# A change to a kernel

A Trainium2 kernel in raw Bass. Each change is traced through the code before it is run; then its result is given, and at the end why.

## The inputs

From the reference program:

~~~python
kernel_name = 'mk_decoder_postln_d2_seqx_r8_21abf2'
~~~

The reference program's inputs, by name, type and shape:

~~~text
x: float32 [2, 512, 128]
ctx_768: float32 [2, 77, 96]
mask_1x1xSxS2_bk0: bool [1, 1, 512, 77]
L0_attn_ln_g: float32 [128]
L0_attn_ln_b: float32 [128]
L0_attn_Wq: float32 [128, 128]
L0_attn_bq: float32 [128]
L0_attn_Wk: float32 [128, 128]
L0_attn_bk: float32 [128]
L0_attn_Wv: float32 [128, 128]
L0_attn_bv: float32 [128]
L0_attn_Wo: float32 [128, 128]
L0_attn_bo: float32 [128]
L0_xattn_ln_gamma: float32 [128]
L0_xattn_ln_beta: float32 [128]
L0_xattn_Wq: float32 [128, 1024]
L0_xattn_Wkv: float32 [96, 2048]
L0_xattn_Wo: float32 [1024, 128]
L0_xattn_bo: float32 [128]
L0_ffn_shared_w1: float32 [512, 128]
L0_ffn_shared_b1: float32 [512]
L0_ffn_shared_w2: float32 [128, 512]
L0_ffn_shared_b2: float32 [128]
L0_ffn_router_w: float32 [8, 128]
L0_ffn_router_b: float32 [8]
L0_ffn_spec_w1: float32 [8, 512, 128]
L0_ffn_spec_b1: float32 [8, 512]
L0_ffn_spec_w2: float32 [8, 128, 512]
L0_ffn_spec_b2: float32 [8, 128]
L1_attn_ln_w: float32 [128]
L1_attn_ln_b: float32 [128]
L1_attn_Wq: float32 [128, 128]
L1_attn_Wk: float32 [128, 128]
L1_attn_Wv: float32 [128, 256]
L1_attn_Wb: float32 [128, 4]
L1_attn_o_norm_w: float32 [64]
L1_attn_Wo: float32 [256, 128]
L1_xattn_Wq: float32 [128, 128]
L1_xattn_bq: float32 [128]
L1_xattn_Wk: float32 [96, 128]
L1_xattn_bk: float32 [128]
L1_xattn_Wv: float32 [96, 128]
L1_xattn_bv: float32 [128]
L1_xattn_Wo: float32 [128, 128]
L1_xattn_bo: float32 [128]
L1_xattn_ln_gamma: float32 [128]
L1_xattn_ln_beta: float32 [128]
L1_ffn_gate_w: float32 [8, 128]
L1_ffn_expert_gate: float32 [8, 352, 128]
L1_ffn_expert_up: float32 [8, 352, 128]
L1_ffn_expert_down: float32 [8, 128, 352]
L1_ffn_shared_gate: float32 [352, 128]
L1_ffn_shared_up: float32 [352, 128]
L1_ffn_shared_down: float32 [128, 352]
~~~

## The kernel

This version passes the check below. Parts that the changes do not touch are left out, as marked.

~~~python
import numpy as np
import concourse.bass as bass
from concourse import mybir
from contextlib import ExitStack
FP = mybir.dt.float32
U32 = mybir.dt.uint32
I32 = mybir.dt.int32
U8 = mybir.dt.uint8
F16 = mybir.dt.float16
ALU = mybir.AluOpType
ACT = mybir.ActivationFunctionType
AX = mybir.AxisListType
P = 128
B, S, D = 2, 512, 128
HT = S // P
NT = B * HT
CTX, CD = 77, 96
# ... lines 18 to 20 left out
NE = E + 1
# ... lines 22 to 24 left out
F1C = [(0, 128), (128, 128), (256, 96)]
GH, GK, GV = 4, 32, 64
CH = 32
NC = S // CH
NM = HT * GH
EH = 16
EP = EH * CTX
EK = (EP + P - 1) // P
# ... lines 33 to 40 left out
ROFF = {}
_o = 0
for _n, _w in ROWS:
    ROFF[_n] = (_o, _w)
    _o += _w
RTOT = _o
# ... lines 47 to 54 left out
def program(nc, a):
    ctx = ExitStack()
    with ctx:
# ... lines 58 to 61 left out
        ps = ctx.enter_context(nc.psum_tensor("ps", [P, 8, 512], FP))
        tabs = sb("tabs", [P, TTOT])
        cols = sb("cols", [P, len(COLS)])
        rows = sb("rows", [P, RTOT])
        spread = sb("spread", [CTX, EK * P])
        ctxT = sb("ctxT", [CD, B * CTX])
# ... lines 68 to 73 left out
        w1f = sb("w1f", [P, NE * F0])
# ... lines 75 to 82 left out
        we = sb("we", [P, 2, 128])
        wekv = sb("wekv", [CD, 256])
        def tab(n):
            return tabs[:, TOFF[n][0]:TOFF[n][0] + TOFF[n][1]]
# ... lines 87 to 90 left out
        ident = tab("ident")
        z = sb("z", [P, NT, D])
        xT = sb("xT", [P, B * S])
        res = sb("res", [P, NT, D])
        pre = sb("pre", [P, NT, D])
        bn6 = sb("bn6", [P, NT, 6])
        bn2 = sb("bn2", [P, NT, 2])
        rt = sb("rt", [P, 3, 64])
        arena = sb("arena", [P, ARENA])
        hid = sb("hid", [P, 2, 4, 512])
# ... lines 101 to 131 left out
        d_qk = cut(2, HT, 8, GK)
        d_r = cut(2, HT, GH, GV + GK)
        d_u = cut(2, HT, GH, GV)
        d_w = cut(2, HT, GH * GK)
        d_S = cut(NC, 2, GV)
        d_P = cut(2 * NM, CH)
        pbd = cut(2 * NM, 128)
# ... lines 139 to 144 left out
        mbd = w1f[:, 0:2 * NM * 128].rearrange("p (m j) -> p m j", j=128)
# ... lines 146 to 159 stand in the diff
        f_dn = arena[:, FD:FW].bitcast(F16).rearrange("p (s e f) -> p s e f", s=2, e=NE)
        xs, hp = [], []
# ... lines 162 to 178 left out
        def s(name):
            if name not in sems:
                sems[name] = sem(name)
            return sems[name]
        LOADS = [("x", res[:, :, :], a["x"].rearrange("(t p) d -> p t d", p=P)),
# ... lines 184 to 199 left out
                 ("spread", spread[:, :], a["spread"])]
        def need(eng, *names):
# ... lines 202 to 207 stand in the diff
            return slice(half * S, half * S + S)
        def til(half):
            return slice(half * HT, half * HT + HT)
# ... lines 211 to 233 left out
        def r_e(half):
            return sm[:, 160 + 32 * half:192 + 32 * half].rearrange("p (t e) -> p t e", e=E)
# ... lines 236 to 252 left out
        def _(pool):
# ... lines 254 to 256 left out
            def split(n):
# ... lines 258 to 263 left out
                nc.gpsimd.tensor_tensor(dst[:, 1], stage, dst[:, 0], ALU.subtract).then_inc(s("w_split"), 1)
            split(0)
            split(1)
            for t in range(NT):
                pool.wait_ge(s("b_max"), t + 1)
                nc.gpsimd.tensor_tensor(
# ... lines 270 to 272 left out
                    ALU.subtract).then_inc(s("b_sub"), 1)
# ... lines 274 to 278 left out
            nc.gpsimd.memset(inv_x[:, 0:CH * CH:CH + 1], 1.0).then_inc(s("d_zero"), 1)
            nc.gpsimd.memset(w2f[:, 0:2 * NM * 128], 0.0)
            nc.gpsimd.memset(pbd, 0.0)
            nc.gpsimd.memset(d_S[:, 0, :, :], 0.0).then_inc(s("d_zero"), 1)
            pool.wait_ge(s("d_zero"), 3)
            pool.wait_ge(s("d_pt"), 1)
            for c in range(4):
                q = slice(CH * c, CH * c + CH)
                ins = nc.gpsimd.tensor_tensor(pbd[q, :, q], d_P[q, :, :],
# ... lines 288 to 301 stand in the diff
                turn(A, half, "a_g", "a_b")
# ... lines 303 to 355 left out
            def split_x(which, half):
                use = (F, H)[which]
                turn(use, half)
                act.wait_ge(s("xT_ready"), nth(use, half))
                if which:
                    act.wait_ge(s("w_split"), 12)
                nc.scalar.activation(xs[which][:, half, 0, :], xT[:, tok(half)], ACT.Copy, scale=XS).then_inc(
                    s("x_high"), 1)
            def r_exp(which, half):
                act.wait_ge(s("r_shift"), 2 * which + half + 1)
                nc.scalar.activation(r_e(half), r_e(half), ACT.Exp).then_inc(s("r_exp"), 1)
            split_x(0, 0)
            r_exp(0, 0)
            for half in range(2):
                for e in range(NE):
# ... lines 371 to 376 left out
                    for c in range(C0 + 1):
# ... lines 378 to 384 left out
                        if c >= 1:
# ... lines 386 to 392 stand in the diff
                        turn(G, 0, "d_g", "d_b")
# ... lines 394 to 397 left out
            for half in range(2):
# ... lines 399 to 401 left out
                for t in range(HT):
                    act.wait_ge(s("d_qkv"), HT * half + t + 1)
                    nc.scalar.activation(hid[:, half, t, :], ps[:, 4 * half + t, :], ACT.Silu).then_inc(
# ... lines 405 to 408 left out
            for half in range(2):
                for w in range(3):
                    act.wait_ge(s("d_turn_ps"), 3 * half + w + 1)
                    nc.scalar.activation(d_T[:, half, w, :], ps[:, 4 * half + w, :], ACT.Copy).then_inc(
                        s("d_turn"), 1)
            act.wait_ge(s("d_ab"), 1)
# ... lines 415 to 420 stand in the diff
                for t in range(HT):
                    nc.scalar.activation(d_u[:, half, t, :, :], uw[:, t, :, 0:GV], ACT.Copy)
                    ins = nc.scalar.activation(d_w[:, half, t, :].rearrange("p (h k) -> p h k", h=GH),
                                               uw[:, t, :, GV:96], ACT.Copy)
                ins.then_inc(s("d_uw"), 1)
# ... lines 426 to 442 stand in the diff
            for i in range(NT + 2):
                if i < NT:
                    act.wait_ge(s("e_sc"), i + 1)
                    act.wait_ge(s("e_scale"), i // HT + 1)
# ... lines 447 to 463 left out
                if 2 <= i:
                    t = i - 2
# ... lines 466 to 476 stand in the diff
                act.wait_ge(s("f_h"), n + 1)
                if g >= 2:
                    act.wait_ge(s("f_y"), g - 1)
                nc.scalar.activation(hp[1][0:w, g % 2, 0, c, :], hid[0:w, g % 2, c, :], ACT.Copy).then_inc(
                    s("f_high"), 1)
            for n in range(6 * NE):
                g, c = divmod(n, 3)
                w = F1C[c][1]
                if g >= 2:
                    act.wait_ge(s("f_low"), n - 5)
                act.wait_ge(s("f_gate_ps"), n + 1)
                nc.scalar.activation(hid[0:w, g % 2, c, :], ps[0:w, 2 * (n % 2), :], ACT.Silu,
# ... lines 489 to 494 stand in the diff
            done = [0]
            def link(ins):
                done[0] += 1
                ins.then_inc(s("dve_chain"), 1)
                dve.wait_ge(s("dve_chain"), done[0])
            def bc(ap, shape):
                return ap.to_broadcast(shape)
            def inv_sqrt(v, y, w):
                link(nc.vector.tensor_scalar(w.bitcast(U32), v.bitcast(U32), 1, None,
                                             ALU.logical_shift_right))
                link(nc.vector.tensor_scalar(y.bitcast(I32), w.bitcast(I32), -1.0, MAGIC, ALU.mult, ALU.add))
                for _ in range(3):
                    link(nc.vector.tensor_tensor(w, y, y, ALU.mult))
                    link(nc.vector.scalar_tensor_tensor(w, w, -0.5, v, ALU.mult, ALU.mult))
                    link(nc.vector.scalar_tensor_tensor(y, w, 1.5, y, ALU.add, ALU.mult))
            def norm(src, dst, half):
                for t in range(HT * half, HT * half + HT):
                    ins = nc.vector.bn_stats(bn6[:, t, :], src[:, t, :])
                link(ins)
                for t in range(HT * half, HT * half + HT):
                    ins = nc.vector.bn_aggr(bn2[:, t, :], bn6[:, t, :])
                link(ins)
                v, w, y = rt[:, 0, 0:HT], rt[:, 1, 0:HT], rt[:, 2, 0:HT]
                link(nc.vector.tensor_scalar(v, bn2[:, til(half), 1], 1e-5, None, ALU.add))
                inv_sqrt(v, y, w)
                for t in range(HT):
                    ins = nc.vector.tensor_scalar(dst[:, HT * half + t, :], src[:, HT * half + t, :],
                                                  bn2[:, HT * half + t, 0:1], y[:, t:t + 1],
                                                  ALU.subtract, ALU.mult)
                return ins
            def rowb(n, k):
                return row(n).unsqueeze(1).to_broadcast([P, k, ROFF[n][1]])
            def shift(which, half, extra):
                L, Ex = r_l(half), r_e(half)
                dve.wait_ge(s("r_logit"), 2 * which + half + 1)
                lp = ps[:, 6 + half, 0:HT * E].rearrange("p (t e) -> p t e", e=E)
                if extra is None:
                    link(nc.vector.tensor_copy(L, lp))
                else:
                    link(nc.vector.tensor_tensor(L, lp, rowb(extra, HT), ALU.add))
                m = sm[:, 300:304]
                link(nc.vector.tensor_reduce(m, L, AX.X, ALU.max))
                nc.vector.tensor_tensor(Ex, L, m.unsqueeze(2).to_broadcast([P, HT, E]),
                                        ALU.subtract).then_inc(s("r_shift"), 1)
            def route(which, half, eps):
                L, Ex, m = r_l(half), r_e(half), sm[:, 300:304]
                dve.wait_ge(s("r_exp"), 2 * which + half + 1)
                link(nc.vector.tensor_reduce(m, Ex, AX.X, ALU.add))
                link(nc.vector.reciprocal(sm[:, 308:312], m))
                link(nc.vector.tensor_tensor(L, Ex, sm[:, 308:312].unsqueeze(2).to_broadcast([P, HT, E]),
                                             ALU.mult))
                top = sm[:, 320:352].rearrange("p (t e) -> p t e", e=E)
                for t in range(HT):
                    ins = nc.vector.max(top[:, t, :], L[:, t, :])
                link(ins)
                for t in range(HT):
                    ins = nc.vector.max_index(idx[:, t, :], top[:, t, :], L[:, t, :])
                link(ins)
                at = sm[:, 352:384].rearrange("p (t e) -> p t e", e=E)
                link(nc.vector.tensor_copy(at, idx[:, :, :]))
                link(nc.vector.tensor_tensor(sm[:, 312:316], top[:, :, 0], top[:, :, 1], ALU.add))
                link(nc.vector.tensor_scalar(sm[:, 312:316], sm[:, 312:316], eps, WS * HS, ALU.add, ALU.mult))
                link(nc.vector.reciprocal(sm[:, 316:320], sm[:, 312:316]))
                link(nc.vector.tensor_tensor(top[:, :, 0:2], top[:, :, 0:2],
                                             sm[:, 316:320].unsqueeze(2).to_broadcast([P, HT, 2]), ALU.mult))
                iota = tab("iota").unsqueeze(1).to_broadcast([P, HT, E])
                hit = [sm[:, 384:416].rearrange("p (t e) -> p t e", e=E),
                       sm[:, 416:448].rearrange("p (t e) -> p t e", e=E)]
                for k in range(2):
                    link(nc.vector.tensor_tensor(hit[k], iota,
                                                 at[:, :, k:k + 1].to_broadcast([P, HT, E]), ALU.is_equal))
                    link(nc.vector.tensor_tensor(hit[k], hit[k],
                                                 top[:, :, k:k + 1].to_broadcast([P, HT, E]), ALU.mult))
                nc.vector.tensor_tensor(comb[:, til(half), :], hit[0], hit[1], ALU.add).then_inc(
                    s("r_comb"), 1)
                dve.wait_ge(s("r_comb"), 2 * which + half + 1)
# ... lines 571 to 587 left out
            for half in range(2):
# ... lines 589 to 591 left out
                nc.vector.scalar_tensor_tensor(a_o[:, tok(half)], a_vs, 0.5, a_th[:, tok(half)],
                                               ALU.mult, ALU.add).then_inc(s("a_o"), 1)
# ... lines 594 to 600 left out
            for half in range(2):
                link(norm(pre, res, half))
                norm(res, z, half).then_inc(s("z_ready"), 1)
                link(nc.vector.tensor_tensor(pre[:, til(half), :], res[:, til(half), :], rowb("x_bo", HT),
                                             ALU.add))
            def low_x(which, half):
                dve.wait_ge(s("x_high"), 2 * which + half + 1)
# ... lines 608 to 613 stand in the diff
                    dve.wait_ge(s("b_sc"), i + 1)
# ... lines 615 to 632 left out
                if 2 <= i < NT + 2:
                    t = i - 2
                    dve.wait_ge(s("b_pv"), t + 1)
                    nc.vector.tensor_tensor(
                        b_o[:, t % 2, :].rearrange("p (h d) -> p h d", d=XD),
                        ps[:, 6:8, :].rearrange("p b (h d) -> p (b h) d", d=XD),
                        rs[t % 3].unsqueeze(2).to_broadcast([P, XH, XD]), ALU.mult).then_inc(s("b_o"), 1)
                if 3 <= i:
# ... lines 641 to 643 left out
                    nc.vector.tensor_tensor(pre[:, t, :], ps[:, ring(n), 0:128], pre[:, t, :],
                                            ALU.add).then_inc(s("b_yadd"), 1)
                    if t % HT == HT - 1:
                        dve.wait_ge(s("b_yadd"), t + 1)
                        half = t // HT
                        if half == 1:
# ... lines 650 to 659 stand in the diff
                    if e == 0:
                        ins = nc.vector.scalar_tensor_tensor(pre[:, t, :], y, 1.0 / (WS * HS), pre[:, t, :],
# ... lines 662 to 666 left out
            def c_low(g):
                for c in range(C0):
                    dve.wait_ge(s("c_high"), C0 * g + c + 1)
                    nc.vector.scalar_tensor_tensor(hp[0][:, g % 2, 1, c, :], hid[:, g % 2, c, :], HS,
                                                   hp[0][:, g % 2, 0, c, :], ALU.mult,
                                                   ALU.subtract).then_inc(s("c_low"), 1)
            route(0, 0, 0.0)
            def twice(half):
# ... lines 675 to 682 stand in the diff
                    if g + 1 < 2 * NE:
                        c_low(g + 1)
                    dve.wait_ge(s("c_y"), g + 1)
                    gather(0, half, e, 4 + g % 2).then_inc(s("c_acc"), 1)
# ... lines 687 to 693 stand in the diff
                    if g == NE + 2:
                        norm(res, z, 0).then_inc(s("z_ready"), 1)
# ... lines 696 to 698 left out
            norm(res, z, 1).then_inc(s("z_ready"), 1)
            twice(1)
            for half in range(2):
# ... lines 702 to 708 left out
                vv, ww, yy = rt[:, 0, 0:32], rt[:, 1, 0:32], rt[:, 2, 0:32]
# ... lines 710 to 722 left out
                nc.vector.tensor_tensor(d_P[:, NM * half:NM * half + NM, :].rearrange("p (t h) k -> p t h k", t=HT),
                                        d_qk[:, half, :, 4:8, :],
                                        b3.unsqueeze(3).to_broadcast([P, HT, GH, GK]), ALU.mult)
# ... lines 726 to 731 stand in the diff
                                ).then_inc(s("d_ab"), 1)
            dve.wait_ge(s("d_ab"), 1)
# ... lines 734 to 740 left out
            for sz in (2, 4, 8, 16):
                g, step = CH // (2 * sz), 2 * sz * (CH + 1)
# ... lines 743 to 776 left out
            ins.then_inc(s("d_ybd"), 1)
            for half in range(2):
                dve.wait_ge(s("d_mt"), half + 1)
                nc.vector.tensor_tensor(mbd[:, NM * half:NM * half + NM, :],
                                        ps[:, 4 * half:4 * half + 4, :].rearrange("p c (t j) -> p (c t) j", j=128),
                                        tab("blk_neg").unsqueeze(1).to_broadcast([P, NM, 128]),
# ... lines 783 to 789 stand in the diff
                dve.wait_ge(s("d_ws"), half + 1)
                nc.vector.tensor_tensor(d_u[:, half, :, :, :], d_u[:, half, :, :, :],
                                        ps[:, 4 * half:4 * half + 4, 0:256].rearrange("p h (t w) -> p t h w", t=HT),
                                        ALU.subtract).then_inc(s("d_u"), 1)
            for half in range(2):
# ... lines 795 to 799 left out
                vv, ww, yy = rt[:, 0, 0:16], rt[:, 1, 0:16], rt[:, 2, 0:16]
# ... lines 801 to 807 left out
                nc.vector.tensor_tensor(
                    o, o, row("d_on").unsqueeze(1).unsqueeze(1).to_broadcast([P, HT, GH, GV]),
                    ALU.mult).then_inc(s("d_on"), 1)
# ... lines 811 to 852 stand in the diff
                link(nc.vector.tensor_scalar(vv, vv, 1e-24, None, ALU.max))
                inv_sqrt(vv, yy, ww)
# ... lines 855 to 860 stand in the diff
                    dve.wait_ge(s("e_pv"), t + 1)
# ... lines 862 to 867 left out
                if 2 <= i:
                    t = i - 2
                    dve.wait_ge(s("e_y"), t + 1)
# ... lines 871 to 902 stand in the diff
                    w = F1C[c][1]
                    dve.wait_ge(s("f_silu"), n + 1)
                    dve.wait_ge(s("f_up_ps"), n + 1)
# ... lines 906 to 916 stand in the diff
            mm = nc.tensor.matmul
# ... lines 918 to 925 stand in the diff
                turn(A, half, z)
            need(pe, "wa")
            for half in range(2):
                pe.wait_ge(s("xT_ready"), nth(A, half))
                for j in range(3):
                    mm(ps[:, 3 * half + j, :], wa[:, j, :], xT[:, tok(half)], start=True, stop=True).then_inc(
                        s("a_qkv_ps"), 1)
            for half in range(2):
                pe.wait_ge(s("a_prod"), half + 1)
                mm(ps[:, 3 * half, :], tab("head8"), a_prod[:, tok(half)], start=True, stop=True).then_inc(
# ... lines 936 to 1034 left out
            def logits(which, half):
                pe.wait_ge(s("xT_ready"), nth(H if which else F, half))
                for t in range(HT):
                    ins = mm(ps[:, 6 + half, E * t:E * t + E],
                             xT[:, S * half + 128 * t:S * half + 128 * t + 128], router[:, which, :],
                             start=True, stop=True)
                ins.then_inc(s("r_logit"), 1)
# ... lines 1042 to 1068 left out
            def d_project(half):
                pe.wait_ge(s("xT_ready"), nth(G, half))
# ... lines 1071 to 1081 left out
                             start=True, stop=True)
                ins.then_inc(s("d_beta_ps"), 1)
# ... lines 1084 to 1096 stand in the diff
                    half = g // NE
# ... lines 1098 to 1109 left out
            d_betas(0)
# ... lines 1111 to 1116 stand in the diff
                    for t in range(HT):
                        src = (d_qk[:, half, t, 4:8, :], d_P[:, NM * half + GH * t:NM * half + GH * t + GH, :], d_qk[:, half, t, 0:4, :])[w]
                        ins = nc.tensor.transpose(ps[:, 4 * half + w, 128 * t:128 * t + 128], src, ident)
# ... lines 1120 to 1125 stand in the diff
                        for c in range(4):
                            n = 128 * t + CH * c
                            ins = mm(ps[CH * c:CH * c + CH, 4 * half + h, 64 * t:64 * t + 64],
# ... lines 1129 to 1136 stand in the diff
                        ins = mm(ps[:, 4 * half + t, 96 * h:96 * h + 96], ybd[:, NM * half + HT * h + t, :],
# ... lines 1138 to 1151 left out
                ins.then_inc(s("d_wT_ps"), 1)
# ... lines 1153 to 1163 stand in the diff
            d_new(0)
            for n in range(NC - 1):
                if n + 1 < NC - 1:
                    d_new(n + 1)
                if n >= 1:
# ... lines 1169 to 1178 stand in the diff
                    for t in range(HT):
                        for c in range(4):
                            n = 128 * t + CH * c
                            ins = mm(ps[CH * c:CH * c + CH, 4 * half + h, GV * t:GV * t + GV],
# ... lines 1183 to 1202 stand in the diff
                for w in range(2):
# ... lines 1204 to 1209 left out
                for t in range(HT):
                    for w in range(2):
                        ins = mm(ps[:, 4 * half + 2, 128 * t:128 * t + 128],
# ... lines 1213 to 1241 stand in the diff
                for t in range(HT):
                    ins = mm(ps[:, 2 * half + 1, 128 * t:128 * t + 128],
                             xT[:, S * half + 128 * t:S * half + 128 * t + 128], we[:, 0, :],
# ... lines 1245 to 1251 stand in the diff
                        pe.wait_ge(s("e_exp"), i)
# ... lines 1253 to 1269 left out
                if 2 <= i:
                    t = i - 2
                    pe.wait_ge(s("e_o"), t + 1)
                    nc.tensor.transpose(ps[:, 6 + t % 2, 256:384], e_o[:, t % 2, :], ident).then_inc(
# ... lines 1274 to 1284 left out
                if 2 <= i:
                    t = i - 2
                    pe.wait_ge(s("e_oT"), t + 1)
# ... lines 1288 to 1296 stand in the diff
                    pe.wait_ge(s("x_low"), 2 + half + 1)
# ... lines 1298 to 1306 left out
            def f_out(g):
                half, e = divmod(g, NE)
                pe.wait_ge(s("f_low"), 3 * (g + 1))
# ... lines 1310 to 1320 left out
            for g in range(2 * NE + 1):
                if g < 2 * NE:
# ... lines 1323 to 1328 stand in the diff
    j = p % CH
# ... lines 1330 to 1338 left out
    vm = (r[:, None] // CTX == h[None, :]) & (r[:, None] < EP)
    t["vmask"] = vm.reshape(EK, P, 144).transpose(1, 0, 2).reshape(P, EK * 144)
    tabs = np.concatenate([np.asarray(t[n], np.float32) for n, _ in TABS], 1)
    spread = (np.arange(CTX)[:, None] == r[None, :] % CTX) & (r[None, :] < EP)
    return tabs, spread.astype(np.float32)
def kernel(**inputs):
# ... lines 1345 to 1347 left out
    tabs, spread = tables()
# ... lines 1349 to 1390 left out
~~~

## The check

Each version is built for the chip and then run in the instruction-level simulator with its race detector on. The run must end, and the outputs must be finite and agree with the reference within bounds. A version can fail by a data race, a semaphore race, a deadlock, NaN or inf, wrong values, a read of memory that it has not written, or a refusal by the build. The simulator fills memory that was never written with NaN and refuses most reads of bytes that still belong to an earlier tile.

## Change 1, to the kernel above

~~~diff
--- before.py
+++ after.py
@@ -146,14 +146,19 @@
         ybd = w2f[:, 0:2 * NM * 128].rearrange("p (m j) -> p m j", j=128)
         d_T = wx[:, 0:3072].rearrange("p (b w n) -> p b w n", b=2, w=3)
         d_wT = wx[:, 3072:4096].rearrange("p (b n) -> p b n", b=2)
-        e_kT = w1f[:, 0:B * EP].rearrange("p (b n) -> p b n", b=B)
+        e_kv = z[0:CTX, :, :].rearrange("p t d -> p (t d)")[:, 0:B * 272].rearrange(
+            "p (b n) -> p b n", b=B)
+        e_k1 = xT[:, 0:B * CTX].rearrange("p (b k) -> p b k", b=B)
+        flat = hid[:, :, :, :].rearrange("p a c n -> p (a c n)")
+        e_sq = flat[0:CTX, 0:B * 128].rearrange("p (b n) -> p b n", b=B)
+        e_kT = flat[:, 0:B * EP].rearrange("p (b n) -> p b n", b=B)
+        e_p = w1f[:, 0:2 * EP].rearrange("p (a n) -> p a n", a=2)
         e_q = w1f[:, B * EP:B * EP + 1024].rearrange("p (b n) -> p b n", b=B)
         e_o = w1f[:, B * EP + 1024:B * EP + 1280].rearrange("p (b n) -> p b n", b=2)
         e_oT = w1f[:, B * EP + 1280:B * EP + 1536].rearrange("p (b n) -> p b n", b=2)
         e_vb = w2f[:, 0:B * EK * 144].rearrange("p (b k n) -> p b k n", b=B, k=EK)
-        e_kv = w1f[0:CTX, B * EP:B * EP + B * 272].rearrange("p (b n) -> p b n", b=B)
-        e_p = hid[:, :, :, :].rearrange("p a c n -> p (a c n)")[:, 0:2 * EP].rearrange("p (a n) -> p a n", a=2)
         e_pT = w2f[:, B * EK * 144:B * EK * 144 + EK * 128].rearrange("p (k n) -> p k n", k=EK)
+        VG = [(b, k, min(k + 3, EK)) for b in range(B) for k in range(0, EK, 3)]
         FD = NE * 2 * F1
         FW = FD + NE * 3 * D
         f_gu = arena[:, 0:FD].bitcast(F16).rearrange("p (s e f) -> p s e f", s=2, e=NE)
@@ -202,6 +207,8 @@
             for n in names:
                 eng.wait_ge(s("in_" + n), 16)
         A, X, F, G, EX, H = range(6)
+        def turn_bank(use, half):
+            return 4 * half + 3 if use == EX else 6 + half
         def nth(use, half):
             return 2 * use + half + 1
         def tok(half):
@@ -288,14 +295,33 @@
                                               tab("low_incl")[q, :].unsqueeze(1).to_broadcast([CH, 2 * NM, CH]),
                                               ALU.mult)
             ins.then_inc(s("d_pbd"), 1)
+            pool.wait_ge(s("e_k1"), 1)
+            pool.wait_ge(s("d_ybd"), 1)
+            pool.wait_ge(s("d_pbd"), 1)
+            for b in range(B):
+                nc.gpsimd.tensor_tensor(e_kT[:, b, :].rearrange("p (h k) -> p h k", k=CTX),
+                                        e_k1[:, b, :].unsqueeze(1).to_broadcast([P, EH, CTX]),
+                                        tab("ehead").unsqueeze(2).to_broadcast([P, EH, CTX]),
+                                        ALU.mult).then_inc(s("e_kT"), 1)
+            vm = tab("vmask").rearrange("p (k n) -> p k n", k=EK)
+            for n, (b, k0, k1) in enumerate(VG):
+                pool.wait_ge(s("e_spread"), n + 1)
+                nc.gpsimd.tensor_tensor(e_vb[:, b, k0:k1, :], e_vb[:, b, k0:k1, :], vm[:, k0:k1, :],
+                                        ALU.mult).then_inc(s("e_vb"), 1)
             for n in range(6, 12):
                 split(n)
+            for n in range(6 * NE):
+                g, c = divmod(n, 3)
+                w = F1C[c][1]
+                pool.wait_ge(s("f_high"), n + 1)
+                nc.gpsimd.tensor_tensor(hp[1][0:w, g % 2, 1, c, :], hid[0:w, g % 2, c, :],
+                                        hp[1][0:w, g % 2, 0, c, :], ALU.subtract).then_inc(s("f_low"), 1)
         @block.scalar
         def _(act):
             def turn(use, half, g=None, b=None):
                 act.wait_ge(s("turned"), nth(use, half))
                 kw = dict(scale=col(g), bias=col(b)) if g else {}
-                nc.scalar.activation(xT[:, tok(half)], ps[:, 6 + half, :], ACT.Identity, **kw).then_inc(
+                nc.scalar.activation(xT[:, tok(half)], ps[:, turn_bank(use, half), :], ACT.Identity, **kw).then_inc(
                     s("xT_ready"), 1)
             need(act, "cols")
             for half in range(2):
@@ -386,7 +412,7 @@
                             act.wait_ge(s("c_h"), C0 * g + c)
                             nc.scalar.activation(hp[0][:, g % 2, 0, c - 1, :], hid[:, g % 2, c - 1, :], ACT.Copy,
                                                  scale=HS).then_inc(s("c_high"), 1)
-                    if g == 0:
+                    if g == 3:
                         split_x(0, 1)
                         r_exp(0, 1)
                     if g == 2 * NE - 3:
@@ -415,6 +441,9 @@
             nc.scalar.activation(d_P.rearrange("p (b t) i -> p b t i", b=8),
                                  ps[:, :, 0:256].rearrange("p b (t w i) -> p b t w i", t=HT, w=2)[:, :, :, 1, :],
                                  ACT.Copy).then_inc(s("d_pt"), 1)
+            act.wait_ge(s("e_kT_ps"), 1)
+            nc.scalar.activation(e_k1, ps[:, 0, 0:B * CTX].rearrange("p (b k) -> p b k", b=B),
+                                 ACT.Copy).then_inc(s("e_k1"), 1)
             for half in range(2):
                 act.wait_ge(s("d_uw_ps"), half + 1)
                 uw = ps[:, 4 * half:4 * half + 4, 0:384].rearrange("p t (h w) -> p t h w", h=GH)
@@ -426,17 +455,18 @@
             for half in range(2):
                 act.wait_ge(s("d_wT_ps"), half + 1)
                 nc.scalar.activation(d_wT[:, half, :], ps[:, 4 * half, :], ACT.Copy).then_inc(s("d_wT"), 1)
+            for n, (b, k0, k1) in enumerate(VG):
+                act.wait_ge(s("e_vb_ps"), n + 1)
+                nc.scalar.activation(e_vb[:, b, k0:k1, :],
+                                     ps[:, 6 + n % 2, 0:144 * (k1 - k0)].rearrange("p (k n) -> p k n", n=144),
+                                     ACT.Copy).then_inc(s("e_spread"), 1)
             for half in range(2):
                 for w in range(2):
                     act.wait_ge(s("d_oT_ps"), 2 * half + w + 1)
                     nc.scalar.activation(d_T[:, half, w, :], ps[:, 4 * half + w, :], ACT.Copy).then_inc(
                         s("d_oT"), 1)
-            for b in range(B):
-                act.wait_ge(s("e_kT_ps"), b + 1)
-                nc.scalar.activation(d_wT[:, b, 0:CTX], ps[:, b, 0:CTX], ACT.Copy).then_inc(s("e_kT1"), 1)
             for half in range(2):
                 turn(EX, half)
-            for half in range(2):
                 act.wait_ge(s("e_q_ps"), half + 1)
                 nc.scalar.activation(e_q[:, half, :], ps[:, 2 * half, :], ACT.Identity,
                                      bias=col("e_bq")).then_inc(s("e_q"), 1)
@@ -466,11 +496,8 @@
                     act.wait_ge(s("e_oT_ps"), t + 1)
                     nc.scalar.activation(e_oT[:, t % 2, :], ps[:, 6 + t % 2, 256:384], ACT.Copy).then_inc(
                         s("e_oT"), 1)
-            for half in range(2):
-                split_x(1, half)
-            for half in range(2):
-                act.wait_ge(s("r_shift"), 2 + half + 1)
-                nc.scalar.activation(r_e(half), r_e(half), ACT.Exp).then_inc(s("r_exp"), 1)
+            split_x(1, 0)
+            r_exp(1, 0)
             def f_high(n):
                 g, c = divmod(n, 3)
                 w = F1C[c][1]
@@ -489,6 +516,9 @@
                                      scale=1.0 / (XS * WS)).then_inc(s("f_silu"), 1)
                 if n >= 1:
                     f_high(n - 1)
+                if n == 3 * 6:
+                    split_x(1, 1)
+                    r_exp(1, 1)
             f_high(6 * NE - 1)
         @block.vector
         def _(dve):
@@ -608,6 +638,11 @@
                 nc.vector.scalar_tensor_tensor(xs[which][:, half, 1, :], xT[:, tok(half)], XS,
                                                xs[which][:, half, 0, :], ALU.mult, ALU.subtract).then_inc(
                     s("x_low"), 1)
+            def to_experts(half):
+                norm(pre, res, half).then_inc(s("z_ready"), 1)
+                dve.wait_ge(s("z_ready"), nth(F, half))
+                link(nc.vector.tensor_tensor(pre[:, til(half), :], res[:, til(half), :],
+                                             rowb("f_b2", HT), ALU.add))
             rs = [sm[:, 48:64], sm[:, 448:464], sm[:, 464:480]]
             for i in range(NI):
                 if i < NT:
@@ -650,10 +685,8 @@
                             low_x(0, 0)
                             need(dve, "tabs")
                             shift(0, 0, "f_rb")
-                        norm(pre, res, half).then_inc(s("z_ready"), 1)
-                        dve.wait_ge(s("z_ready"), nth(F, half))
-                        nc.vector.tensor_tensor(pre[:, til(half), :], res[:, til(half), :],
-                                                rowb("f_b2", HT), ALU.add)
+                        else:
+                            to_experts(half)
             def gather(which, half, e, bank):
                 for t in range(HT * half, HT * half + HT):
                     y = ps[:, bank, 128 * (t % HT):128 * (t % HT) + 128]
@@ -675,8 +708,6 @@
                 nc.vector.tensor_tensor(pre[:, til(half), :], res[:, til(half), :], res[:, til(half), :],
                                         ALU.add)
             c_low(0)
-            low_x(0, 1)
-            shift(0, 1, "f_rb")
             for half in range(2):
                 for e in range(NE):
                     g = NE * half + e
@@ -687,7 +718,12 @@
                     dve.wait_ge(s("c_acc"), g + 1)
                     if e == 1:
                         join(half, 6 + half, "c_b2", half + 1)
-                    if g == 3:
+                    if g == 0:
+                        to_experts(1)
+                    if g == 2:
+                        low_x(0, 1)
+                        shift(0, 1, "f_rb")
+                    if g == 4:
                         route(0, 1, 0.0)
                     if g == NE:
                         link(norm(pre, res, 0))
@@ -726,6 +762,20 @@
                 nc.vector.tensor_tensor(d_r[:, half, :, :, GV:96], d_qk[:, half, :, 4:8, :],
                                         b3.unsqueeze(3).to_broadcast([P, HT, GH, GK]), ALU.mult).then_inc(
                     s("d_norm"), 1)
+            link(nc.vector.memset(e_kv[:, :, 256:272], 1.0))
+            dve.wait_ge(s("e_kv_ps"), 1)
+            o = ROFF["e_bk"][0]
+            nc.vector.tensor_tensor(e_kv[:, :, 0:256], ps[0:CTX, 3, :].rearrange("p (b n) -> p b n", b=B),
+                                    rows[0:CTX, o:o + 256].unsqueeze(1).to_broadcast([CTX, B, 256]),
+                                    ALU.add).then_inc(s("e_kv"), 1)
+            dve.wait_ge(s("e_kv"), 1)
+            link(nc.vector.tensor_tensor(e_sq, e_kv[:, :, 0:128], e_kv[:, :, 0:128], ALU.mult))
+            vv, ww, yy = rt[0:CTX, 0, 0:B], rt[0:CTX, 1, 0:B], rt[0:CTX, 2, 0:B]
+            link(nc.vector.tensor_reduce(vv, e_sq, AX.X, ALU.add))
+            link(nc.vector.tensor_scalar(vv, vv, 1e-24, None, ALU.max))
+            inv_sqrt(vv, yy, ww)
+            nc.vector.tensor_tensor(e_kv[:, :, 0:128], e_kv[:, :, 0:128],
+                                    yy.unsqueeze(2).to_broadcast([CTX, B, 128]), ALU.mult).then_inc(s("e_kn"), 1)
             dve.wait_ge(s("d_gram"), 2)
             nc.vector.transpose(inv_a[:, :],
                                 ps[:, :, 0:256].rearrange("p b (t w i) -> p i b t w", t=HT, w=2)[:, :, :, :, 0]
@@ -783,7 +833,7 @@
                                         ALU.mult).then_inc(s("d_mbd"), 1)
             for n in range(NC - 1):
                 dve.wait_ge(s("d_step"), n + 1)
-                nc.vector.tensor_tensor(d_S[:, n + 1, :, :], ps[:, 2 * (n % 4):2 * (n % 4) + 2, 0:GV], d_S[:, n, :, :],
+                nc.vector.tensor_tensor(d_S[:, n + 1, :, :], ps[:, 2 * (n % 3):2 * (n % 3) + 2, 0:GV], d_S[:, n, :, :],
                                         ALU.add).then_inc(s("d_state"), 1)
                 dve.wait_ge(s("d_state"), n + 1)
             for half in range(2):
@@ -811,42 +861,14 @@
             for half in range(2):
                 join(half, 4 * half + 2, "d_y", half + 1)
                 norm(pre, res, half).then_inc(s("z_ready"), 1)
-            ones = e_kv[:, :, 256:272]
-            dve.wait_ge(s("z_ready"), nth(EX, 1))
-            link(nc.vector.memset(ones, 1.0))
-            for b in range(B):
-                dve.wait_ge(s("e_kv_ps"), b + 1)
-                o = ROFF["e_bk"][0]
-                link(nc.vector.tensor_tensor(e_kv[:, b, 0:256], ps[0:CTX, 2 + b, 0:256],
-                                             rows[0:CTX, o:o + 256], ALU.add))
-                link(nc.vector.tensor_tensor(e_kT[0:CTX, b, 0:128], e_kv[:, b, 0:128], e_kv[:, b, 0:128],
-                                             ALU.mult))
-                vv, ww, yy = rt[0:CTX, 0, 0:1], rt[0:CTX, 1, 0:1], rt[0:CTX, 2, 0:1]
-                link(nc.vector.tensor_reduce(vv, e_kT[0:CTX, b, 0:128], AX.X, ALU.add))
-                link(nc.vector.tensor_scalar(vv, vv, 1e-24, None, ALU.max))
-                inv_sqrt(vv, yy, ww)
-                nc.vector.tensor_scalar(e_kv[:, b, 0:128], e_kv[:, b, 0:128], yy, None, ALU.mult).then_inc(
-                    s("e_kn"), 1)
-            for b in range(B):
-                dve.wait_ge(s("e_kT1"), b + 1)
-                nc.vector.tensor_tensor(e_kT[:, b, :].rearrange("p (h k) -> p h k", k=CTX),
-                                        d_wT[:, b, 0:CTX].unsqueeze(1).to_broadcast([P, EH, CTX]),
-                                        tab("ehead").unsqueeze(2).to_broadcast([P, EH, CTX]),
-                                        ALU.mult).then_inc(s("e_kT"), 1)
-            vm = tab("vmask").rearrange("p (k n) -> p k n", k=EK)
-            for b in range(B):
-                for g in range(4):
-                    n = 4 * b + g
-                    w = min(3, EK - 3 * g)
-                    dve.wait_ge(s("e_vb_ps"), n + 1)
-                    nc.vector.tensor_tensor(e_vb[:, b, 3 * g:3 * g + w, :],
-                                            ps[:, 4 + n % 2, 0:144 * w].rearrange("p (k n) -> p k n", k=w),
-                                            vm[:, 3 * g:3 * g + w, :], ALU.mult).then_inc(s("e_vb"), 1)
             for half in range(2):
                 dve.wait_ge(s("e_qt_ps"), half + 1)
+                nc.vector.tensor_tensor(z[:, til(half), :],
+                                        ps[:, 2 * half + 1, :].rearrange("p (t d) -> p t d", t=HT),
+                                        rowb("e_bq", HT), ALU.add).then_inc(s("e_qt"), 1)
+            dve.wait_ge(s("e_qt"), 2)
+            for half in range(2):
                 qp = z[:, til(half), :]
-                link(nc.vector.tensor_tensor(qp, ps[:, 2 * half + 1, :].rearrange("p (t d) -> p t d", t=HT),
-                                             rowb("e_bq", HT), ALU.add))
                 link(nc.vector.tensor_tensor(pre[:, til(half), :], qp, qp, ALU.mult))
                 vv, ww, yy = rt[:, 0, 0:HT], rt[:, 1, 0:HT], rt[:, 2, 0:HT]
                 link(nc.vector.tensor_reduce(vv, pre[:, til(half), :], AX.X, ALU.add))
@@ -855,6 +877,18 @@
                 nc.vector.tensor_scalar(sm[:, 256 + HT * half:260 + HT * half], yy, 8.0 ** -0.5, None,
                                         ALU.mult).then_inc(s("e_scale"), 1)
                 link(nc.vector.tensor_tensor(pre[:, til(half), :], qp, rowb("e_bo", HT), ALU.add))
+            def e_tail(half, step):
+                hs = til(half)
+                if step == 0:
+                    link(norm(pre, z, half))
+                elif step == 1:
+                    link(nc.vector.tensor_tensor(z[:, hs, :], z[:, hs, :], rowb("e_g", HT), ALU.mult))
+                    link(nc.vector.tensor_tensor(z[:, hs, :], z[:, hs, :], rowb("e_b", HT), ALU.add))
+                    link(nc.vector.tensor_tensor(pre[:, hs, :], z[:, hs, :], res[:, hs, :], ALU.add))
+                else:
+                    norm(pre, res, half).then_inc(s("z_ready"), 1)
+                    dve.wait_ge(s("z_ready"), nth(H, half))
+                    link(nc.vector.tensor_copy(pre[:, hs, :], res[:, hs, :]))
             for i in range(NT + 2):
                 if 1 <= i <= NT:
                     t = i - 1
@@ -871,32 +905,16 @@
                     nc.vector.tensor_tensor(pre[:, t, :], ps[:, 6 + t % 2, 384:512], pre[:, t, :],
                                             ALU.add).then_inc(s("e_yadd"), 1)
                     dve.wait_ge(s("e_yadd"), t + 1)
-                    if t % HT == HT - 1:
-                        half = t // HT
-                        hs = til(half)
-                        link(norm(pre, z, half))
-                        link(nc.vector.tensor_tensor(z[:, hs, :], z[:, hs, :], rowb("e_g", HT), ALU.mult))
-                        link(nc.vector.tensor_tensor(z[:, hs, :], z[:, hs, :], rowb("e_b", HT), ALU.add))
-                        link(nc.vector.tensor_tensor(pre[:, hs, :], z[:, hs, :], res[:, hs, :], ALU.add))
-                        link(norm(pre, res, half))
-                        nc.vector.tensor_copy(pre[:, hs, :], res[:, hs, :]).then_inc(s("z_ready"), 1)
-            for half in range(2):
-                low_x(1, half)
-                shift(1, half, None)
-                route(1, half, 1e-20)
+                    if HT <= i - 1 < HT + 3:
+                        e_tail(0, i - 1 - HT)
+            low_x(1, 0)
+            shift(1, 0, None)
             def f_acc(g):
                 dve.wait_ge(s("f_y"), g + 1)
                 gather(1, g // NE, g % NE, 4 + g % 2).then_inc(s("f_acc"), 1)
                 dve.wait_ge(s("f_acc"), g + 1)
-                if g % NE == NE - 1:
-                    half = g // NE
-                    norm(pre, res, half).then_inc(s("out_ready"), 1)
-            def f_low(n):
-                g, c = divmod(n, 3)
-                w = F1C[c][1]
-                dve.wait_ge(s("f_high"), n + 1)
-                nc.vector.tensor_tensor(hp[1][0:w, g % 2, 1, c, :], hid[0:w, g % 2, c, :],
-                                        hp[1][0:w, g % 2, 0, c, :], ALU.subtract).then_inc(s("f_low"), 1)
+                if g == NE or g == 2 * NE - 1:
+                    norm(pre, res, g // NE if g > NE else 0).then_inc(s("out_ready"), 1)
             for g in range(2 * NE):
                 for c in range(3):
                     n = 3 * g + c
@@ -906,11 +924,17 @@
                     nc.vector.scalar_tensor_tensor(hid[0:w, g % 2, c, :], ps[0:w, 2 * (n % 2) + 1, :],
                                                    HS / (XS * WS), hid[0:w, g % 2, c, :], ALU.mult,
                                                    ALU.mult).then_inc(s("f_h"), 1)
-                    if n >= 1:
-                        f_low(n - 1)
+                if g == 0:
+                    route(1, 0, 1e-20)
                 if g >= 1:
                     f_acc(g - 1)
-            f_low(6 * NE - 1)
+                if 1 <= g <= 3:
+                    e_tail(1, g - 1)
+                if g == 5:
+                    low_x(1, 1)
+                    shift(1, 1, None)
+                if g == 6:
+                    route(1, 1, 1e-20)
             f_acc(2 * NE - 1)
         @block.tensor
         def _(pe):
@@ -918,8 +942,8 @@
             def turn(use, half, src):
                 pe.wait_ge(s("z_ready"), nth(use, half))
                 for t in range(HT):
-                    ins = nc.tensor.transpose(ps[:, 6 + half, 128 * t:128 * t + 128], src[:, HT * half + t, :],
-                                              ident)
+                    ins = nc.tensor.transpose(ps[:, turn_bank(use, half), 128 * t:128 * t + 128],
+                                              src[:, HT * half + t, :], ident)
                 ins.then_inc(s("turned"), 1)
             need(pe, "tabs")
             for half in range(2):
@@ -1084,13 +1108,13 @@
             for g in range(2 * NE + 1):
                 if g < 2 * NE:
                     c_hidden(g)
-                if g == 0:
-                    turn(F, 1, res)
-                    logits(0, 1)
                 if g == 2 * NE:
                     d_project(0)
                 if g >= 1:
                     c_out(g - 1)
+                if g == 3:
+                    turn(F, 1, res)
+                    logits(0, 1)
                 if g == 2 * NE - 4:
                     turn(G, 0, z)
                 if g % NE == 1:
@@ -1111,6 +1135,11 @@
             turn(G, 1, z)
             d_project(1)
             d_betas(1)
+            need(pe, "wekv", "spread")
+            for b in range(B):
+                ins = mm(ps[0:CTX, 3, 256 * b:256 * b + 256], ctxT[:, CTX * b:CTX * b + CTX], wekv[:, :],
+                         start=True, stop=True)
+            ins.then_inc(s("e_kv_ps"), 1)
             for half in range(2):
                 pe.wait_ge(s("d_norm"), half + 1)
                 for w in range(3):
@@ -1120,6 +1149,8 @@
                     ins.then_inc(s("d_turn_ps"), 1)
             for half in range(2):
                 pe.wait_ge(s("d_turn"), 3 * half + 3)
+                if half == 0:
+                    pe.wait_ge(s("e_kv"), 1)
                 for h in range(GH):
                     q = slice(GK * h, GK * h + GK)
                     for t in range(HT):
@@ -1129,8 +1160,14 @@
                                      d_T[q, half, 0, n:n + CH], d_T[q, half, 1:3, n:n + CH],
                                      start=True, stop=True, tile_position=(GK * h, CH * c))
                 ins.then_inc(s("d_gram"), 1)
+            pe.wait_ge(s("e_kn"), 1)
+            pe.wait_ge(s("d_ab"), 1)
+            pe.wait_ge(s("d_pt"), 1)
+            for b in range(B):
+                ins = nc.tensor.transpose(ps[:, 0, CTX * b:CTX * b + CTX], e_kv[:, b, 0:128], ident[0:CTX, 0:CTX])
+            ins.then_inc(s("e_kT_ps"), 1)
+            pe.wait_ge(s("e_k1"), 1)
             pe.wait_ge(s("d_ybd"), 1)
-            pe.wait_ge(s("d_pt"), 1)
             for half in range(2):
                 for t in range(HT):
                     for h in range(GH):
@@ -1153,11 +1190,11 @@
             def d_new(n):
                 t, c = divmod(n, 4)
                 q = slice(CH * c, CH * c + CH)
-                if n >= 4:
-                    pe.wait_ge(s("d_state"), n - 3)
+                if n >= 3:
+                    pe.wait_ge(s("d_state"), n - 2)
                 for b in range(2):
                     for h in range(GH):
-                        mm(ps[GK * h:GK * h + GK, 2 * (n % 4) + b, 0:GV], d_qk[q, b, t, 4 + h, :],
+                        mm(ps[GK * h:GK * h + GK, 2 * (n % 3) + b, 0:GV], d_qk[q, b, t, 4 + h, :],
                            d_u[q, b, t, h, :], start=True, stop=False, tile_position=(CH * c, GK * h),
                            skip_group_check=True)
             pe.wait_ge(s("d_wT"), 2)
@@ -1169,10 +1206,19 @@
                     pe.wait_ge(s("d_state"), n)
                 t, c = divmod(n, 4)
                 for b in range(2):
-                    ins = mm(ps[:, 2 * (n % 4) + b, 0:GV], mbd[:, NM * b + HT * c + t, :], d_S[:, n, b, :],
+                    ins = mm(ps[:, 2 * (n % 3) + b, 0:GV], mbd[:, NM * b + HT * c + t, :], d_S[:, n, b, :],
                              start=False, stop=True, skip_group_check=True)
                 ins.then_inc(s("d_step"), 1)
+                if n < len(VG):
+                    e_b, k0, k1 = VG[n]
+                    if n >= 2:
+                        pe.wait_ge(s("e_spread"), n - 1)
+                    for k in range(k0, k1):
+                        ins = mm(ps[:, 6 + n % 2, 144 * (k - k0):144 * (k - k0) + 144],
+                                 spread[:, 128 * k:128 * k + 128], e_kv[:, e_b, 128:272], start=True, stop=True)
+                    ins.then_inc(s("e_vb_ps"), 1)
             pe.wait_ge(s("d_state"), NC - 1)
+            pe.wait_ge(s("e_spread"), len(VG))
             for half in range(2):
                 for h in range(GH):
                     q = slice(GK * h, GK * h + GK)
@@ -1183,20 +1229,22 @@
                                      d_wT[q, half, n:n + CH], d_S[q, 4 * t + c, half, :],
                                      start=True, stop=True, tile_position=(GK * h, CH * c))
                 ins.then_inc(s("d_ws"), 1)
-            pe.wait_ge(s("d_pbd"), 1)
             for half in range(2):
                 pe.wait_ge(s("d_u"), half + 1)
                 for h in range(GH):
                     q = slice(GK * h, GK * h + GK)
                     for t in range(HT):
-                        mm(ps[:, 4 * half + h, GV * t:GV * t + GV], pbd[:, NM * half + HT * h + t, :],
-                           d_u[:, half, t, h, :], start=True, stop=False, skip_group_check=True)
                         for c in range(4):
                             n = 128 * t + CH * c
-                            ins = mm(ps[CH * c:CH * c + CH, 4 * half + h, GV * t:GV * t + GV],
-                                     d_T[q, half, 2, n:n + CH], d_S[q, 4 * t + c, half, :],
-                                     start=False, stop=True, tile_position=(GK * h, CH * c),
-                                     skip_group_check=True)
+                            mm(ps[CH * c:CH * c + CH, 4 * half + h, GV * t:GV * t + GV],
+                               d_T[q, half, 2, n:n + CH], d_S[q, 4 * t + c, half, :],
+                               start=True, stop=False, tile_position=(GK * h, CH * c), skip_group_check=True)
+            pe.wait_ge(s("d_pbd"), 1)
+            for half in range(2):
+                for h in range(GH):
+                    for t in range(HT):
+                        ins = mm(ps[:, 4 * half + h, GV * t:GV * t + GV], pbd[:, NM * half + HT * h + t, :],
+                                 d_u[:, half, t, h, :], start=False, stop=True, skip_group_check=True)
                 ins.then_inc(s("d_o_ps"), 1)
             for half in range(2):
                 pe.wait_ge(s("d_on"), half + 1)
@@ -1213,29 +1261,9 @@
                                  d_T[:, half, w, 128 * t:128 * t + 128], wdo[:, w, :],
                                  start=(w == 0), stop=(w == 1))
                 ins.then_inc(s("d_y"), 1)
-            need(pe, "we", "wekv", "spread")
-            pe.wait_ge(s("z_ready"), nth(EX, 0))
-            for b in range(B):
-                mm(ps[0:CTX, 2 + b, 0:256], ctxT[:, CTX * b:CTX * b + CTX], wekv[:, :],
-                   start=True, stop=True).then_inc(s("e_kv_ps"), 1)
-            for b in range(B):
-                pe.wait_ge(s("e_kn"), b + 1)
-                nc.tensor.transpose(ps[:, b, 0:CTX], e_kv[:, b, 0:128], ident[0:CTX, 0:CTX]).then_inc(
-                    s("e_kT_ps"), 1)
+            need(pe, "we")
             for half in range(2):
                 turn(EX, half, res)
-            for b in range(B):
-                for g in range(4):
-                    n = 4 * b + g
-                    if n >= 2:
-                        pe.wait_ge(s("e_vb"), n - 1)
-                    for k in range(3 * g, min(3 * g + 3, EK)):
-                        ins = mm(ps[:, 4 + n % 2, 144 * (k - 3 * g):144 * (k - 3 * g) + 144],
-                                 spread[:, 128 * k:128 * k + 128], e_kv[:, b, 128:272], start=True, stop=True)
-                    ins.then_inc(s("e_vb_ps"), 1)
-            pe.wait_ge(s("e_vb"), 8)
-            pe.wait_ge(s("e_kT"), 2)
-            for half in range(2):
                 pe.wait_ge(s("xT_ready"), nth(EX, half))
                 mm(ps[:, 2 * half, :], we[:, 0, :], xT[:, tok(half)], start=True, stop=True).then_inc(
                     s("e_q_ps"), 1)
@@ -1245,7 +1273,9 @@
                              start=True, stop=True)
                 ins.then_inc(s("e_qt_ps"), 1)
             pe.wait_ge(s("e_q"), 2)
-            pe.wait_ge(s("e_scale"), 2)
+            pe.wait_ge(s("e_qt"), 2)
+            pe.wait_ge(s("e_kT"), 2)
+            pe.wait_ge(s("e_vb"), len(VG))
             for i in range(NT + 2):
                 if i < NT:
                     if i >= 1:
@@ -1288,9 +1318,8 @@
                     mm(ps[:, 6 + t % 2, 384:512], e_oT[:, t % 2, :], we[:, 1, :], start=True,
                        stop=True).then_inc(s("e_y"), 1)
             pe.wait_ge(s("e_yadd"), NT)
-            for half in range(2):
-                turn(H, half, res)
-                logits(1, half)
+            turn(H, 0, res)
+            logits(1, 0)
             def f_hidden(g):
                 half, e = divmod(g, NE)
                 if e == 0:
@@ -1323,6 +1352,9 @@
                     f_hidden(g)
                 if g >= 1:
                     f_out(g - 1)
+                if g == 5:
+                    turn(H, 1, res)
+                    logits(1, 1)
 def tables():
     p = np.arange(P)
     k = np.arange(CH)
~~~

### Trace

1. The hunks, in order.
- Views: e_kv moves to z[0:77], e_k1 to xT[:,0:154], e_sq and e_kT to hid, and e_p to w1f. VG is new.
- turn_bank puts EX in banks 3 and 7.
- Pool gains e_kT, the e_vb mask and f_low.
- ACT: split_x(0,1) moves to g==3. e_k1 and the e_spread copies are new. The EX turns interleave with e_q. split_x(1,1) and r_exp(1,1) go to n==18.
- DVE: to_experts(1) at g==0, shift(0,1) at g==2, route(0,1) at g==4. The e_kv work moves into d, the state ring becomes n%3, and e_qt and e_tail are new. The H half 1 work goes to f g==5 and g==6.
- PE: F half 1 turns at g==3. e_kv goes to bank 3, e_kT to bank 0, and the spread matmuls run inside the scan. The d_o order changes. turn(H,1) and logits(1,1) go to g==5.

2. Constants. EP=16*77=1232, EK=10, and VG has 4 groups per b, 8 in all. `r_e` gives 32 columns for HT=4, so E=8 and NE=9. NC=16, so the scan runs n=0..14 and n<8 emits every VG group. `e_spread` reaches 8.

3. Can the F half 1 move stall? PE g=3 issues c_hidden(3), c_out(2), then turn(F,1), which waits z_ready 6. DVE supplies that in `to_experts(1)` at g=0, after c_y 1. ACT reaches `if g == 3:` after consuming c_hidden(3), which PE has already issued. DVE g=2 needs c_high of group 3 and c_y 3, both earlier than the turn, and then waits x_high 2. ACT gives x_high and PE gives r_logit. No cycle. G's z_ready values 7 and 8 still come after 6.

4. e_kv in bank 3. DVE signals `s("e_kv")` after reading bank 3, and gram half 0 waits for it. d_turn uses banks 0-2 and 4-6. Whether the SiLU read of bank 3 precedes the new matmul depends on left-out lines (399-401, d_betas), so no finding rests on it. The bank 0 transpose waits d_ab and d_pt, which cover the DVE and ACT readers of gram. d_uw waits e_k1. Closed.

5. Scan. Steps use banks 0..5. d_new(3) waits d_state 1, the state of step 0. d_new(14) waits 12, the state of step 11 in the same slot. Spread groups use banks 6 and 7. Group 2 waits e_spread 1 and group 7 waits 6. e_vb overlays ybd in w2f, but the e_vb_ps matmuls follow the d_uw matmuls, and the Trainium skill (TensorE page) says matmuls complete in program order. `pe.wait_ge(s("e_spread"), len(VG))` guards banks 6 and 7 before d_ws. Closed.

6. Is e_k1 still being read when xT is rewritten? Pool reads xT[:,0:154] for e_kT after e_k1, d_ybd and d_pbd. ACT turn(EX,0) writes xT[:,0:512] after `turned`, which rests on z_ready 9 from DVE. PE waits `s("e_kT"), 2` only after both EX turns. The printed ACT lines between wait d_uw_ps, d_wT_ps, e_vb_ps and d_oT_ps, none from Pool. d_pbd precedes the read. No printed wait orders Pool's read before ACT's write. By time the scan lies between them, so a real overlap is unlikely, but the ordering gap is open and a detector may report it.

7. e phase. EX half 0: bank 3, q in 0, qt in 1. Half 1: bank 7, q in 2, qt in 3. Bank 3 is rewritten after xT_ready shows ACT has read it. ACT alternates turn and e_q exactly as PE does. `e_q`, `e_qt`, `e_kT` and `e_vb` are all waited before the scores. e_tail(0,0..2) runs at i=5,6,7, after t=3 is added at i=5, and gives z_ready 11 for H half 0.

8. f_low on Pool. SBUF operands only, so Pool can access them. It follows f_high n+1. ACT's reuse of hid waits f_low n-5, exactly the chunk six earlier. hp reuse waits f_y. Closed.

9. H half 1: does the supplier of xT_ready 12 come before the point where PE needs it? PE, g=5, in order:
`f_hidden(g)`
`f_out(g - 1)`
`if g == 5:` / `turn(H, 1, res)` / `logits(1, 1)`.
turn(H,1) waits z_ready 12. DVE gives it in e_tail(1,2) at g=3, after f_acc(2), so that passes. logits(1,1) begins `pe.wait_ge(s("xT_ready"), nth(H ...))`, which is 2*5+1+1=12. ACT's A, X, F, G and EX turns plus H half 0 give 11. The twelfth is in split_x(1,1).

10. ACT's position: loop trip n=18, g=6, c=0. Before split_x(1,1) that trip runs `act.wait_ge(s("f_gate_ps"), n + 1)`, so 19. Groups 0..5 hold chunks 0..17, which give 18 gate increments at three per group. The 19th belongs to f_hidden(6). The body of f_hidden is partly left out, but `f_low` waits 3*(g+1) in f_out and DVE's n=3*g+c fix three chunks per group.
PE issues f_hidden(6) at g=6, behind logits(1,1). So PE waits for ACT's twelfth xT_ready and ACT waits for PE's nineteenth f_gate_ps.

11. Can another engine break it? DVE at g=5 finishes chunks 15..17 and f_acc(4), then waits x_high 4 in low_x(1,1), also from ACT. Pool waits for f_high of chunk 17 at most, which ACT issues in trip n=18 after the same wait. Nobody else raises xT_ready or f_gate_ps. The ring is closed.

12. Weighing. The PE/ACT cycle in steps 9-11 is met on every schedule, since both waits are in printed program order. The xT overwrite in step 6 comes earlier in the kernel but is only a possible report. The forecast is a hang in the last expert phase, with a race report on xT as the alternative.

Verdict before the run: it deadlocks (chance of passing: 3 in 100).

### Result

The version failed with a data race.

~~~text
RaceCondition: Single-core race (core 0)
WRITE(xT) without proper synchronization with prior op READ(xT) which is Pool instruction #43, but this WRITE is only synchronized with Pool instructions through #42.
Prior Instruction I-162 :  PL TensorTensor wait:S[d_pbd]>=1 out=[dt.float32@hid_set:[[4096, 128], [1, 1232]]] in=[dt.float32@xT_set:[[1024, 128], [0, 16], [1, 77]], dt.float32@tabs_set+416:[[1880, 128], [1, 16], [0, 77]]] op=AluOpType.mult  update:S[e_kT]++1
Current Instruction I-982 : ACT Activation wait:S[turned]>=9 out=[dt.float32@xT_set:[[1024, 128], [1, 512]]] in=[dt.float32@ps_set+1536:[[4096, 128], [1, 512]], 0, 1, 0] func=ActivationFunctionType.Identity  update:S[xT_ready]++1
~~~

## Trying a fix

Step 6: Pool #43 (I-162) reads xT; ACT I-982, `turn(EX, 0)`, knows Pool only through #42. ACT needs `e_kT` at 2. Steps 9-11 leave the ring at `n == 3 * 6`. The reordered d_o pass is a further slip: later `start=True` matmuls clear earlier columns' written-bits.

~~~diff
--- before.py
+++ after.py
@@ -466,4 +466,5 @@
                     nc.scalar.activation(d_T[:, half, w, :], ps[:, 4 * half + w, :], ACT.Copy).then_inc(
                         s("d_oT"), 1)
+            act.wait_ge(s("e_kT"), 2)
             for half in range(2):
                 turn(EX, half)
@@ -517,5 +518,5 @@
                 if n >= 1:
                     f_high(n - 1)
-                if n == 3 * 6:
+                if n == 3 * 6 - 1:
                     split_x(1, 1)
                     r_exp(1, 1)
@@ -1232,4 +1233,5 @@
             for half in range(2):
                 pe.wait_ge(s("d_u"), half + 1)
+                pe.wait_ge(s("d_pbd"), 1)
                 for h in range(GH):
                     q = slice(GK * h, GK * h + GK)
@@ -1240,8 +1242,4 @@
                                d_T[q, half, 2, n:n + CH], d_S[q, 4 * t + c, half, :],
                                start=True, stop=False, tile_position=(GK * h, CH * c), skip_group_check=True)
-            pe.wait_ge(s("d_pbd"), 1)
-            for half in range(2):
-                for h in range(GH):
-                    for t in range(HT):
                         ins = mm(ps[:, 4 * half + h, GV * t:GV * t + GV], pbd[:, NM * half + HT * h + t, :],
                                  d_u[:, half, t, h, :], start=False, stop=True, skip_group_check=True)
~~~

Pool's two `e_kT` increments now precede the xT write. At n=17 ACT has already issued the silu that DVE needs before `shift(1, 1, None)`, and `f_high` of chunk 14 that `f_out(4)` needs; n=15 would block on `r_shift`. Each d_o column group now closes before the next start, as the Trainium skill's PSUM page demands. No new wait forms a cycle in the printed order. Overlays whose other uses are left out remain the main risk. Chance of passing: 77 in 100.

The patched version passed the check.

The run confirms that the patched version has no race on xT and no hang, and that its values agree; it was not run on a chip. The `e_kT` wait cures the race, but no run tested the ring or the d_o regrouping alone. The regrouping gives up the deferred `d_pbd` wait. "demands" overstates the PSUM page, which also allows `first_mm` only on the first matmul there, with disjoint columns.

## Why change 1 failed

The message gives the deciding rule: an overwrite needs a synchronised path from the earlier read. ACT's path to Pool ended one instruction short, and the b=1 read of columns 77 to 153 was equally open. Before the change DVE built `e_kT` from `d_wT`, so Pool never read `xT` there. On a chip nothing orders the pair either; the scan lies between them, so an overlap looks improbable, but one would build `e_kT` from overwritten values.

The trace in hindsight. Step 6 reached the pair and the missing wait, then discounted it: "a real overlap is unlikely". Step 12 called the race "only a possible report" and ranked the later hang first. The detector asks for a path of waits, not overlap in time. Since the EX turn precedes the expert loop, the race is met first.

The hang of steps 9 to 11 holds by count (not run). The patched version lacks it: the split at n=17 needs only `f_gate_ps` 18.

No step visited the reordered `d_o_ps` matmuls, which step 1 merely named. With `start=True, stop=False` for every t, each t clears the written bits of the whole 2 KiB bank in that quadrant, as the PSUM page states. The later `pbd` matmul with `start=False` would then overwrite t=0, 1 and 2 instead of adding, giving wrong values (not run). The patched version removes this by adding the `pbd` product of each t before the next t starts.

To carry over. When a buffer is aliased onto memory that another engine later overwrites, require a wait path from the last read to that write, and do not count elapsed time as order. When accumulation groups in one PSUM bank are left open together, check which start flag clears the bits of the others.
